# A change to a kernel

A Trainium2 kernel in raw Bass. Each change is traced through the code before it is run; then its result is given, and at the end why.

## The inputs

From the reference program:

~~~python
kernel_name = 'mk_rec_standalone_d1_rec_r8_165e10'
~~~

The reference program's inputs, by name, type and shape:

~~~text
r_dense_x: float32 [2048, 13]
r_sparse_off: int32 [26, 2048]
L0_rec_sparse_idx: int32 [26, 2048]
L0_rec_emb_tables: float32 [26, 12500, 64]
L0_rec_W_bot0: float32 [13, 512]
L0_rec_b_bot0: float32 [512]
L0_rec_W_bot1: float32 [512, 256]
L0_rec_b_bot1: float32 [256]
L0_rec_W_bot2: float32 [256, 64]
L0_rec_b_bot2: float32 [64]
L0_rec_W_top0: float32 [415, 512]
L0_rec_b_top0: float32 [512]
L0_rec_W_top1: float32 [512, 256]
L0_rec_b_top1: float32 [256]
L0_rec_W_top2: float32 [256, 1]
L0_rec_b_top2: float32 [1]
~~~

## The kernel

This version passes the check below.

~~~python
from contextlib import ExitStack
import concourse.bass as bass
from concourse import mybir
F32 = mybir.dt.float32
BF16 = mybir.dt.bfloat16
F16 = mybir.dt.float16
I32 = mybir.dt.int32
ALU = mybir.AluOpType
ACT = mybir.ActivationFunctionType
AX = mybir.AxisListType
P = 128
T = 26
FEA = T + 1
ROWS = 12500
D = 64
B = 2048
NB = B // P
HALF = B // 2
STEPS = 2 * NB - 1
DENSE, H0, H1 = 13, 512, 256
Y0, Y1 = 512, 256
CH = 256
NCH = B // CH
HCH = CH // 2
QUAD = 4
FPAD = 32
PAD = FPAD - FEA
NJ = (T - PAD + QUAD - 1) // QUAD
SUB = 4
UNITS = HCH // (SUB * QUAD)
GB = 2 * SUB * QUAD
BANK = 512
BEATS = 8
ROWS_LEFT = NB + NB // 2 - 1
LAG = NB - 2
def build(nc, off, idx, tables, xT, Wb0, bb0, Wb1, bb1, Wb2, bb2, Wt0, bt0, Wt1, bt1, Wt2, bt2, out):
    with ExitStack() as ctx:
        def sb(name, shape, dt=F32):
            return ctx.enter_context(nc.sbuf_tensor(name, shape, dt))
        def sem(name):
            return ctx.enter_context(nc.semaphore(name))
        featT = sb("featT", [P, FEA * HALF])
        wt0 = sb("wt0", [P, NJ, Y0])
        z = sb("z", [P, 2, NJ, 2, HCH])
        x_sb = sb("x_sb", [DENSE, B])
        still = sb("still", [P, 2, GB, FPAD])
        moving = sb("moving", [P, 2, GB // QUAD, 2, QUAD, T])
        NR = NB * D
        loop = sb("loop", [P, 2 * NR + 16 * P + NR])
        ge_lo = sb("ge_lo", [P, NB, P], BF16)
        eq_hi = sb("eq_hi", [P, NB, NB], BF16)
        lt_hi = sb("lt_hi", [P, NB, NB], BF16)
        lo_all = sb("lo_all", [P, (T + 1) * NB], F16)
        hi_all = sb("hi_all", [P, (T + 1) * NB], F16)
        lo_slot = sb("lo_slot", [P, NB])
        idx_all = sb("idx_all", [P, (T + 2) * NB], I32)
        idx_slot = sb("idx_slot", [P, 2, NB], I32)
        seg = sb("seg", [P, 2, NB])
        k_row = sb("k_row", [1, T * 32], I32)
        ident = sb("ident", [P, P])
        iota_l = sb("iota_l", [P, P], BF16)
        ones = sb("ones", [P, P], BF16)
        zeros = sb("zeros", [P, P], BF16)
        iota_h = sb("iota_h", [P, NB])
        bag_base = sb("bag_base", [P, NB])
        wt2 = sb("wt2", [P, Y1 // P])
        bias = sb("bias", [P, 16])
        cb0, cb1, cb2, ct0, ct1, ct2 = 0, 4, 6, 7, 11, 13
        def parts(tile, *widths):
            at, found = 0, []
            for w in widths:
                found.append(tile[:, at:at + w])
                at += w
            return found
        rows, member, pooled = parts(loop, 2 * NR, 16 * P, NR)
        rows = rows.rearrange("p (a r) -> p a r", a=2)
        member = member.rearrange("p (s b) -> p s b", b=P)
        top0, top1, wt1, y_out = parts(loop, Y0 // P * CH, Y1 // P * CH, Y0 // P * Y1, 2 * CH)
        top0 = top0.rearrange("p (m c) -> p m c", c=CH)
        top1 = top1.rearrange("p (m c) -> p m c", c=CH)
        wt1 = wt1.rearrange("p (k n) -> p k n", n=Y1)
        early = z[:, :, :, :, :].rearrange("p s n h b -> p (s n h b)")
        wb0, wb1, wb2, hid0 = parts(early, H0, H0 // P * H1, H1 // P * D, H0 // P * CH)
        hid1 = still[:, :, :, :].rearrange("p s b f -> p (s b f)")[:, 0:H1 // P * CH]
        wb1 = wb1.rearrange("p (k n) -> p k n", n=H1)
        wb2 = wb2.rearrange("p (k n) -> p k n", n=D)
        hid0 = hid0.rearrange("p (m c) -> p m c", c=CH)
        hid1 = hid1.rearrange("p (m c) -> p m c", c=CH)
        wb0 = wb0[0:DENSE, :]
        late = featT[:, (FEA - 8) * HALF:]
        TN = T * NB
        PW = STEPS + LAG
        (thr_raw, thr_i, lo_i, hi_i, idx_raw, idx_base, passed, block_end, k_of_step, k_int, off0, thr) = parts(
            late, B, TN, TN, TN, TN, TN, (NB - 1) * PW, NB, 32, 32, 1, B + 1)
        thr_raw, thr_i, lo_i, hi_i, idx_raw, idx_base, k_int = (
            x.bitcast(I32) for x in (thr_raw, thr_i, lo_i, hi_i, idx_raw, idx_base, k_int))
        thr_raw, passed, k_of_step, k_int, off0, thr = (x[0:T, :] for x in (thr_raw, passed, k_of_step, k_int, off0, thr))
        ps = ctx.enter_context(nc.psum_tensor("ps", [P, 8 * BANK], F32))
        def bank(n, k=1):
            return ps[:, n * BANK:(n + k) * BANK]
        COUNTS = bank(3)[:, 0:NB]
        ACC = (0, 4)
        off_in, idx_in, w_in, x_in = sem("off_in"), sem("idx_in"), sem("w_in"), sem("x_in")
        top_in = sem("top_in")
        consts_ready = sem("consts_ready")
        pool_step = sem("pool_step")
        dve_step = sem("dve_step")
        idx_ready = sem("idx_ready")
        thr_ready = sem("thr_ready")
        thr_turned = sem("thr_turned")
        digit_ready = sem("digit_ready")
        hot_ready = sem("hot_ready")
        counts_ready = sem("counts_ready")
        seg_ready = sem("seg_ready")
        kint_ready = sem("kint_ready")
        krow_in = sem("krow_in")
        slot_ready = sem("slot_ready")
        rows_in = [[sem(f"rows_in_{par}{h}") for h in "ab"] for par in ("even_", "odd_")]
        member_ready = sem("member_ready")
        member_used = sem("member_used")
        acc_read = sem("acc_read")
        turned = sem("turned")
        turned_read = sem("turned_read")
        mlp_made = sem("mlp_made")
        mlp_read = sem("mlp_read")
        zeros_ready = sem("zeros_ready")
        staged = sem("staged")
        gram_made = sem("gram_made")
        gram_act = sem("gram_act")
        gram_dve = sem("gram_dve")
        spare_act = sem("spare_act")
        spare_dve = sem("spare_dve")
        x_placed = sem("x_placed")
        top_made = sem("top_made")
        top_read = sem("top_read")
        out_done = [sem("out_done_a"), sem("out_done_b")]
        pool_held, dve_held, pe_held = sem("pool_held"), sem("dve_held"), sem("pe_held")
        block = ctx.enter_context(nc.Block())
        def stair_registers(engine_type, t):
            _, ks = nc.values_load_multi_w_load_instructions(
                k_row[0:1, bass.ds(t * 32, STEPS)], engines=(engine_type,), min_val=0, max_val=NB - 1,
                skip_runtime_bounds_check_because="k is a count of at most 15 blocks")
            return [nc.s_assert_within(k, max(0, s - NB + 1), min(NB - 1, s),
                                       skip_runtime_bounds_check_because="the staircase stays within the blocks")
                    for s, k in enumerate(ks)]
        def beat_steps(u):
            return range(4 * u, min(4 * u + 4, STEPS))
        def each_chunk(engine, do):
            do(0, 0, True, False)
            with engine.Fori(0, NCH // 2 - 1) as i:
                do(2 * i + 1, 1, False, False)
                do(2 * i + 2, 0, False, False)
            do(NCH - 1, 1, False, True)
        def copy_unit(eng, copy, cs, spare, done, c, slot, u):
            unit, par, col = UNITS * c + u, u % 2, u * SUB * QUAD
            eng.wait_ge(gram_made, unit + 5)
            banks = ps[:, (4 + 2 * par) * BANK:(6 + 2 * par) * BANK].rearrange("p (g h j) -> p h g j", h=2, g=SUB)
            def z_of(bag):
                return z[:, slot, :, :, col + bag:col + SUB * QUAD:QUAD].rearrange("p n h g -> p h g n")
            for bag in cs:
                last = copy(z_of(bag)[0:FPAD], banks[32 * bag:32 * bag + 32, :, :, bag * T:bag * T + NJ])
            last.then_inc(spare, 1)
            for m in (1, 2, 3, 0):
                if m == 0:
                    eng.wait_ge(spare, unit + 1)
                r = FPAD if m else FEA
                n = len(range(1 + PAD + m, FEA, QUAD))
                for bag in cs:
                    first = bag * T + PAD + m
                    last = copy(z_of(bag)[32 * m:32 * m + r, :, :, 0:n],
                                banks[32 * bag:32 * bag + r, :, :, first:first + (n - 1) * QUAD + 1:QUAD])
            last.then_inc(done, 1)
        def bags_of(at, rows_of, first, end):
            return featT[rows_of, first * HALF:end * HALF].rearrange("p (f b) -> p b f", b=HALF)[
                :, bass.ds(at, GB)]
        def stage_still(copy, at, slot, first, end):
            copy(still[:, slot, :, first:end], bags_of(at, slice(0, P), first, end))
            if first == 0:
                copy(still[:, slot, :, FEA:], bags_of(at, slice(0, P), 0, PAD))
        def stage_moving(copy, at, slot, half, first, end):
            first = max(first, 1)
            rows_of = slice(D * half, D * half + D)
            return copy(moving[rows_of, slot, :, half, :, first - 1:end - 1],
                        bags_of(at, rows_of, first, end).rearrange("p (g b) f -> p g b f", b=QUAD))
        def gram_unit(c, u):
            pe, unit = nc.tensor, UNITS * c + u
            if u % 2 == 0:
                pe.wait_ge(staged, UNITS // 2 * c + (u // 2 + 1))
            pe.wait_ge(gram_act, unit + 1)
            pe.wait_ge(gram_dve, unit + 1)
            slot = u // 2 % 2
            for g in range(SUB):
                group = SUB * (u % 2) + g
                at = (4 + 2 * (u % 2)) * BANK + 2 * P * g
                last = pe.matmul(ps[:, at:at + 2 * P].rearrange("p (h j) -> p h j", h=2)[:, :, 0:QUAD * T],
                                 still[:, slot, QUAD * group:QUAD * (group + 1)].rearrange("p b f -> p (b f)"),
                                 moving[:, slot, group].rearrange("p h b f -> p h (b f)"), start=True, stop=True)
            last.then_inc(gram_made, 1)
        MLP_FROM = T // 2 - NCH
        MLP_TILES = (0, 1, 2, 3), (4, 5, 6)
        @block.sync
        def _(sp):
            sp.dma_start(idx_raw, idx).then_inc(idx_in, 16)
            sp.dma_start(thr_raw, off).then_inc(off_in, 16)
            sp.dma_start(x_sb[:, :], xT).then_inc(x_in, 16)
            sp.dma_start(wb0, Wb0).then_inc(x_in, 16)
            sp.dma_start(wb1, Wb1.rearrange("(k p) n -> p k n", p=P)).then_inc(x_in, 16)
            sp.dma_start(wb2, Wb2.rearrange("(k p) n -> p k n", p=P)).then_inc(x_in, 16)
            for col, vec, n, w in ((cb0, bb0, H0, P), (cb1, bb1, H1, P), (cb2, bb2, D, D),
                                   (ct0, bt0, Y0, P), (ct1, bt1, Y1, P), (ct2, bt2, 1, 1)):
                sp.dma_start(bias[0:w, col:col + n // w], vec).then_inc(w_in, 16)
            sp.dma_start(wt2[:, :], Wt2).then_inc(w_in, 16)
            sp.dma_start(wt0[:, :, :], Wt0).then_inc(w_in, 16)
            sp.wait_ge(kint_ready, 1)
            sp.dma_start(k_row[0:1, :].rearrange("a (t s) -> a t s", t=T), k_int).then_inc(krow_in, 16)
            sp.wait_ge(turned_read, T + 2)
            sp.dma_start(wt1, Wt1.rearrange("(k p) n -> p k n", p=P)).then_inc(top_in, 16)
            answer = out.rearrange("a (h c b) -> a c h b", h=2, c=NCH)
            for c in range(NCH):
                sp.wait_ge(top_read, 7 * (c + 2))
                sp.dma_start(answer[:, c], y_out[0:1, (c % 2) * CH:(c % 2 + 1) * CH].rearrange(
                    "a (h b) -> a h b", h=2)).then_inc(out_done[c % 2], 16)
            for done in out_done:
                sp.wait_ge(done, 16 + 16 * NCH // 2)
        W_IN = 8 * 16
        @block.gpsimd
        def _(pool):
            g = nc.gpsimd
            small = dict(channel_multiplier=0, allow_small_or_imprecise_dtypes=True)
            g.iota(idx_base, [[ROWS, T], [0, NB]], base=0, channel_multiplier=0).then_inc(consts_ready, 1)
            g.memset(ident[:, :], 0.0).then_inc(pool_step, 1)
            pool.wait_ge(pool_step, 1)
            g.affine_select(out=ident[:, :], in_=ident[:, :], compare_op=ALU.not_equal, fill=1.0, base=0,
                            pattern=[[-1, P]], channel_multiplier=1).then_inc(consts_ready, 1)
            g.iota(block_end, [[P, NB]], base=P, **small).then_inc(consts_ready, 1)
            g.iota(iota_l[:, :], [[1, P]], base=0, **small).then_inc(consts_ready, 1)
            g.iota(iota_h[:, :], [[1, NB]], base=0, **small).then_inc(consts_ready, 1)
            g.iota(bag_base[:, :], [[P, NB]], base=0, **small).then_inc(consts_ready, 1)
            g.memset(ones[:, :], 1.0).then_inc(consts_ready, 1)
            g.memset(zeros[:, :], 0.0).then_inc(consts_ready, 1)
            table_rows = tables.rearrange("t r d -> (t r) d")
            with pool.Fori(0, T // 2) as it:
                for par in range(2):
                    for h in range(2):
                        pool.wait_ge(slot_ready, 4 * it + 2 * par + h + 1)
                        pool.sem_inc(pool_held, 1)
                        for k in range(h * NB // 2, (h + 1) * NB // 2):
                            g.indirect_dma_start(
                                rows[:, par, k * D:(k + 1) * D], None, table_rows,
                                bass.IndirectOffsetOnAxis(ap=idx_slot[:, par, k:k + 1], axis=0),
                            ).then_inc(rows_in[par][h], 16)
            g.memset(moving[0:D, :, :, 1], 0.0).then_inc(pool_step, 1)
            g.memset(moving[D:P, :, :, 0], 0.0).then_inc(pool_step, 1)
            pool.wait_ge(pool_step, 3)
            pool.wait_ge(mlp_read, 7 * NCH + 1)
            g.memset(z[32:D, :, NJ - 1], 0.0).then_inc(zeros_ready, 1)
        CONSTS = 8
        @block.vector
        def _(dve):
            v = nc.vector
            chain = [0]
            def link(ins):
                chain[0] += 1
                ins.then_inc(dve_step, 1)
                dve.wait_ge(dve_step, chain[0])
            dve.wait_ge(idx_in, 16)
            dve.wait_ge(consts_ready, 1)
            v.memset(idx_all[:, TN:], 0)
            v.tensor_tensor(idx_all[:, 0:TN], idx_raw, idx_base, ALU.add).then_inc(idx_ready, 1)
            v.memset(pooled, 0.0).then_inc(acc_read, 1)
            dve.wait_ge(off_in, 16)
            v.memset(lo_all[:, TN:], 0.0)
            v.memset(hi_all[:, TN:], 0.0)
            v.memset(thr[:, 0:1], 0.0)
            v.memset(thr[:, B:B + 1], float(B))
            v.tensor_copy(off0, thr_raw[:, 0:1])
            link(v.tensor_copy(thr[:, 1:B], thr_raw[:, 1:B]))
            s = B // 2
            while s:
                n = B // (2 * s)
                mid = thr[:, s:s + (n - 1) * 2 * s + 1:2 * s]
                left = thr[:, 0:(n - 1) * 2 * s + 1:2 * s]
                right = thr[:, 2 * s:2 * s + (n - 1) * 2 * s + 1:2 * s]
                link(v.tensor_tensor(mid, mid, left, ALU.max))
                link(v.tensor_tensor(mid, mid, right, ALU.min))
                s //= 2
            link(v.tensor_scalar(off0, off0, 0.0, None, ALU.max))
            v.tensor_tensor(thr[:, 0:1], off0, thr[:, 1:2], ALU.min).then_inc(thr_ready, 1)
            dve.wait_ge(consts_ready, CONSTS)
            table = passed.rearrange("p (k j) -> p k j", k=NB - 1)
            v.memset(table[:, :, 0:LAG + 1], 0.0)
            v.memset(table[:, :, LAG + NB:], 1.0)
            starts = thr[:, P:B:P].rearrange("p (k j) -> p k j", k=1).broadcast_to([T, NB - 1, NB - 1])
            ends = block_end[0:T, 0:NB - 1].rearrange("p (k j) -> p k j", j=1).broadcast_to([T, NB - 1, NB - 1])
            link(v.tensor_tensor(table[:, :, LAG + 1:LAG + NB], starts, ends, ALU.is_ge))
            diagonal = passed[:, LAG:LAG + (NB - 1) * (PW - 1)].rearrange("p (k s) -> p s k", k=NB - 1)
            v.memset(k_int, 0)
            link(v.tensor_reduce(k_of_step[:, 0:STEPS], diagonal[:, 0:STEPS, :], AX.X, ALU.add))
            v.tensor_copy(k_int[:, 0:STEPS], k_of_step[:, 0:STEPS]).then_inc(kint_ready, 1)
            dve.wait_ge(thr_turned, 1)
            link(v.tensor_copy(thr_i.rearrange("p (t c) -> p c t", t=T),
                               bank(0)[:, 0:TN].rearrange("p (c t) -> p c t", t=T)))
            link(v.tensor_scalar(lo_i, thr_i, P - 1, None, ALU.bitwise_and))
            link(v.tensor_scalar(hi_i, thr_i, 7, None, ALU.arith_shift_right))
            link(v.tensor_copy(lo_all[:, 0:TN], lo_i))
            link(v.tensor_copy(hi_all[:, 0:TN], hi_i))
            def digits(t):
                hi = hi_all[:, bass.ds(t * NB, NB)].rearrange("p (c h) -> p c h", h=1).broadcast_to([P, NB, NB])
                io = iota_h[:, :].rearrange("p (c h) -> p c h", c=1).broadcast_to([P, NB, NB])
                v.tensor_tensor(eq_hi[:, :, :], hi, io, ALU.is_equal)
                v.tensor_tensor(lt_hi[:, :, :], hi, io, ALU.is_lt)
                v.tensor_copy(lo_slot[:, :], lo_all[:, bass.ds(t * NB, NB)]).then_inc(digit_ready, 1)
                dve.wait_ge(digit_ready, t + 1)
                dve.sem_inc(dve_held, 1)
            def low_digit(c):
                return v.tensor_scalar(ge_lo[:, c, :], iota_l[:, :], lo_slot[:, c:c + 1], None, ALU.is_ge)
            def find_seg(par, t):
                dve.wait_ge(counts_ready, t + 1)
                v.tensor_scalar(seg[:, par, :], COUNTS, -1.0, None, ALU.add).then_inc(seg_ready, 1)
            digits(0)
            for c in range(NB):
                last = low_digit(c)
            last.then_inc(hot_ready, 1)
            find_seg(0, 0)
            def table_sums(par, t):
                ks = stair_registers(mybir.EngineType.DVE, t)
                dve.wait_ge(seg_ready, t + 1)
                dve.sem_inc(dve_held, 1)
                for u in range(BEATS):
                    s1 = beat_steps(u)[-1]
                    seen = STEPS * t + STEPS + (s1 - 16) + 1 if s1 >= 16 else STEPS * t + min(s1 + 16, STEPS - 1) + 1
                    dve.wait_ge(member_used, seen)
                    dve.sem_inc(dve_held, 1)
                    for s in beat_steps(u):
                        last = v.tensor_scalar(member[:, s % 16, :], iota_l[:, :], bag_base[:, bass.ds(ks[s] * -1 + s, 1)],
                                               seg[:, par, bass.ds(ks[s], 1)], ALU.add, ALU.is_equal)
                    last.then_inc(member_ready, 1)
                    if u == 0:
                        digits(t + 1)
                    for c in range(4 * u, min(4 * u + 4, NB)):
                        last = low_digit(c)
                    if u == 3:
                        last.then_inc(hot_ready, 1)
                find_seg(1 - par, t + 1)
            dve.wait_ge(krow_in, 16)
            with dve.Fori(0, T // 2) as it:
                for par in range(2):
                    table_sums(par, 2 * it + par)
            def stage(at, slot, first=0, end=FEA):
                stage_still(v.tensor_copy, at, slot, first, end)
                for half in range(2):
                    last = stage_moving(v.tensor_copy, at, slot, half, first, end)
                if end == FEA:
                    last.then_inc(staged, 1)
            dve.wait_ge(mlp_read, 7 * NCH + 1)
            dve.wait_ge(turned_read, T + 1)
            for batch in range(2):
                stage(GB * batch, batch, 0, T)
            dve.wait_ge(turned_read, T + 2)
            for batch in range(2):
                stage(GB * batch, batch, T)
            def chunk(c, slot, first, last):
                if not first:
                    dve.wait_ge(top_made, 7 * c - 3)
                for u in range(UNITS):
                    if u % 2 == 0 and not (first and u == 0) and not (last and u == UNITS - 2):
                        dve.wait_ge(gram_made, UNITS * c + u + 4)
                        stage(HCH * c + GB * (u // 2 + 1), (u // 2 + 1) % 2)
                    copy_unit(dve, v.tensor_copy, (3,), spare_dve, gram_dve, c, slot, u)
            each_chunk(dve, chunk)
        @block.scalar
        def _(act):
            a = nc.scalar
            def hand_indices(par, t, h):
                w = NB // 2
                a.copy(idx_slot[:, par, h * w:(h + 1) * w],
                       idx_all[:, bass.ds(t * NB + h * w, w)]).then_inc(slot_ready, 1)
            def mlp_tile(c, half, i):
                act.wait_ge(mlp_made, 7 * c + 7 * NCH // 2 * half + i + 1)
                src = bank(6 + i % 2)[:, 0:CH]
                if i < 4:
                    a.activation(hid0[:, i, :], src, ACT.Relu, bias=bias[:, cb0 + i:cb0 + i + 1]).then_inc(mlp_read, 1)
                elif i < 6:
                    a.activation(hid1[:, i - 4, :], src, ACT.Relu,
                                 bias=bias[:, cb1 + i - 4:cb1 + i - 3]).then_inc(mlp_read, 1)
                else:
                    a.activation(featT[D * half:D * half + D, bass.ds(c * CH, CH)], src[0:D, :],
                                 ACT.Relu, bias=bias[0:D, cb2:cb2 + 1]).then_inc(mlp_read, 1)
            def copy_turned(par, t):
                act.wait_ge(turned, t + 1)
                a.copy(featT[:, bass.ds(t * HALF, HALF)], bank(ACC[par], 2)).then_inc(turned_read, 1)
            def table(par, t, tile=None):
                tiles = MLP_TILES[par] if tile else ()
                for i in tiles[:1]:
                    tile(i)
                copy_turned(1 - par, t)
                for i in tiles[1:3]:
                    tile(i)
                act.wait_ge(member_used, t * STEPS + STEPS + ROWS_LEFT)
                hand_indices(par, t + 2, 0)
                for i in tiles[3:]:
                    tile(i)
                act.wait_ge(member_used, t * STEPS + 2 * STEPS)
                hand_indices(par, t + 2, 1)
                a.copy(pooled.rearrange("p (j h d) -> p h j d", h=2, d=D),
                       bank(ACC[par], 2).rearrange("p (h j d) -> p h j d", h=2, d=D)).then_inc(acc_read, 1)
            act.wait_ge(idx_ready, 1)
            for par in range(2):
                for h in range(2):
                    hand_indices(par, par, h)
            act.wait_ge(w_in, W_IN)
            act.wait_ge(thr_turned, 1)
            with act.Fori(0, MLP_FROM) as it:
                for par in range(2):
                    table(par, 2 * it + par)
            for half in range(2):
                with act.Fori(0, NCH // 2) as c:
                    for par in range(2):
                        table(par, 2 * c + (2 * MLP_FROM + NCH * half + par), lambda i: mlp_tile(c, half, i))
            copy_turned(1, T)
            def top_tile(c, slot, i):
                act.wait_ge(top_made, 7 * c + i + 8)
                if i < 4:
                    a.activation(top0[:, i, :], bank(i)[:, 0:CH], ACT.Relu,
                                 bias=bias[:, ct0 + i:ct0 + i + 1]).then_inc(top_read, 1)
                elif i < 6:
                    a.activation(top1[:, i - 4, :], bank(i - 4)[:, 0:CH], ACT.Relu,
                                 bias=bias[:, ct1 + i - 4:ct1 + i - 3]).then_inc(top_read, 1)
                else:
                    act.wait_ge(out_done[slot], 8 * c + (16 - 8 * slot))
                    a.activation(y_out[0:1, slot * CH:(slot + 1) * CH], bank(2)[0:1, 0:CH], ACT.Sigmoid,
                                 bias=bias[0:1, ct2:ct2 + 1]).then_inc(top_read, 1)
            def chunk(c, slot, first, last):
                if not first:
                    act.wait_ge(top_made, 7 * c - 3)
                for u in range(UNITS):
                    copy_unit(act, a.copy, (0, 1, 2), spare_act, gram_act, c, slot, u)
                    if u == UNITS - 2:
                        for half in range(2):
                            x = a.copy(z[D:P, slot, NJ - 1, half, :],
                                       featT[D * half:D * half + D, bass.ds(c * HCH, HCH)])
                        x.then_inc(x_placed, 1)
                    if u and not first:
                        top_tile(c - 1, 1 - slot, u - 1)
            each_chunk(act, chunk)
            for i in range(7):
                top_tile(NCH - 1, 1, i)
        @block.tensor
        def _(pe):
            mm = nc.tensor.matmul
            pe.sem_inc(member_used, STEPS)
            pe.sem_inc(turned_read, 1)
            pe.sem_inc(mlp_read, 1)
            pe.sem_inc(gram_made, 4)
            pe.sem_inc(gram_act, 2)
            pe.sem_inc(gram_dve, 2)
            pe.sem_inc(top_made, 7)
            pe.sem_inc(top_read, 7)
            pe.sem_inc(out_done[0], 16)
            pe.sem_inc(out_done[1], 16)
            pe.wait_ge(consts_ready, CONSTS)
            pe.wait_ge(thr_ready, 1)
            for c in range(NB):
                last = nc.tensor.transpose(bank(0)[:, c * T:(c + 1) * T], thr[:, c * P:(c + 1) * P], ident[0:T, 0:T])
            last.then_inc(thr_turned, 1)
            def count(t):
                pe.wait_ge(hot_ready, t + 1)
                for c in range(NB):
                    mm(COUNTS, ones[:, :], lt_hi[:, c, :], start=(c == 0), stop=False)
                for c in range(NB):
                    last = mm(COUNTS, ge_lo[:, c, :], eq_hi[:, c, :], start=False, stop=(c == NB - 1))
                last.then_inc(counts_ready, 1)
            count(0)
            def top_tile(c, slot, i):
                zc = z[:, slot].rearrange("p n h b -> p n (h b)")
                if i == 0:
                    pe.wait_ge(x_placed, c + 1)
                    pe.wait_ge(gram_act, UNITS * c + (UNITS + 2))
                    pe.wait_ge(gram_dve, UNITS * c + (UNITS + 2))
                if i < 4:
                    pe.wait_ge(top_read, 7 * c + (5, 6, 7, 4)[i])
                    dst = bank(i)[:, 0:CH]
                    pairs = [(wt0[:, n, i * P:(i + 1) * P], zc[:, n]) for n in range(NJ)]
                else:
                    pe.wait_ge(top_read, 7 * c + (11, 11, 13)[i - 4])
                    if i < 6:
                        dst = bank(i - 4)[:, 0:CH]
                        pairs = [(wt1[:, k, (i - 4) * P:(i - 3) * P], top0[:, k, :]) for k in range(Y0 // P)]
                    else:
                        dst = bank(2)[0:1, 0:CH]
                        pairs = [(wt2[:, k:k + 1], top1[:, k, :]) for k in range(Y1 // P)]
                for k, (weights, columns) in enumerate(pairs):
                    last = mm(dst, weights, columns, start=(k == 0), stop=(k == len(pairs) - 1))
                last.then_inc(top_made, 1)
            def mlp_tile(c, half, i):
                n7 = 7 * c + 7 * NCH // 2 * half
                pe.wait_ge(mlp_read, n7 + (1, 1, 2, 3, 5, 5, 7)[i])
                if i < 4:
                    pe.sem_inc(pe_held, 1)
                dst = bank(6 + i % 2)[:, 0:CH]
                if i < 4:
                    mm(dst, wb0[:, i * P:(i + 1) * P], x_sb[:, bass.ds(half * HALF + c * CH, CH)],
                       start=True, stop=True).then_inc(mlp_made, 1)
                elif i < 6:
                    for k in range(H0 // P):
                        last = mm(dst, wb1[:, k, (i - 4) * P:(i - 3) * P], hid0[:, k, :],
                                  start=(k == 0), stop=(k == H0 // P - 1))
                    last.then_inc(mlp_made, 1)
                else:
                    for k in range(H1 // P):
                        last = mm(dst[0:D, :], wb2[:, k, :], hid1[:, k, :], start=(k == 0), stop=(k == H1 // P - 1))
                    last.then_inc(mlp_made, 1)
            def turn(par, t):
                pe.wait_ge(acc_read, t + 1)
                for j in range(NB // 2):
                    last = nc.tensor.transpose(bank(ACC[par], 2)[:, j * P:(j + 1) * P],
                                               pooled[:, j * P:(j + 1) * P], ident[:, :])
                last.then_inc(turned, 1)
            def table(par, it, t, tile=None):
                ks = stair_registers(mybir.EngineType.PE, t)
                acc = ACC[par]
                pe.wait_ge(turned_read, t + 1)
                for h in range(2):
                    mm(bank(acc + h)[:, 0:D], zeros[:, :], zeros[:, 0:D], start=True, stop=False, skip_group_check=True)
                pe.wait_ge(rows_in[par][0], 128 * it + 128)
                for u in range(BEATS):
                    if u == 2:
                        turn(1 - par, t)
                        pe.wait_ge(rows_in[par][1], 128 * it + 128)
                    pe.wait_ge(member_ready, t * BEATS + u + 1)
                    for s in beat_steps(u):
                        mm(ps[:, bass.ds(ks[s] * -D + (s * D + acc * BANK), D)], member[:, s % 16, :],
                           rows[:, par, bass.ds(ks[s] * D, D)], start=False, stop=(s == STEPS - 1),
                           skip_group_check=True).then_inc(member_used, 1)
                    if u == 5:
                        count(t + 1)
                    if tile and u % 2 == 0 and u // 2 < len(MLP_TILES[par]):
                        tile(MLP_TILES[par][u // 2])
            pe.wait_ge(krow_in, 16)
            pe.wait_ge(x_in, 64)
            pe.wait_ge(w_in, W_IN)
            with pe.Fori(0, MLP_FROM) as it:
                for par in range(2):
                    table(par, it, 2 * it + par)
            for half in range(2):
                it0 = MLP_FROM + NCH // 2 * half
                with pe.Fori(0, NCH // 2) as c:
                    for par in range(2):
                        table(par, c + it0, 2 * c + (2 * it0 + par), lambda i: mlp_tile(c, half, i))
            turn(1, T)
            pe.wait_ge(zeros_ready, 1)
            def chunk(c, slot, first, last):
                for u in range(UNITS):
                    gram_unit(c, u)
                    if u and not first:
                        top_tile(c - 1, 1 - slot, u - 1)
                if first:
                    pe.wait_ge(top_in, 16)
            each_chunk(pe, chunk)
            for i in range(7):
                top_tile(NCH - 1, 1, i)
_INS = ["off", "idx", "tables", "xT", "Wb0", "bb0", "Wb1", "bb1", "Wb2", "bb2", "Wt0", "bt0", "Wt1", "bt1", "Wt2", "bt2"]
def kernel(r_dense_x, r_sparse_off, L0_rec_sparse_idx, L0_rec_emb_tables, L0_rec_W_bot0, L0_rec_b_bot0,
           L0_rec_W_bot1, L0_rec_b_bot1, L0_rec_W_bot2, L0_rec_b_bot2, L0_rec_W_top0, L0_rec_b_top0,
           L0_rec_W_top1, L0_rec_b_top1, L0_rec_W_top2, L0_rec_b_top2):
    import numpy as np
    import concourse.bacc as bacc
    from concourse.bass_utils import run_bass_kernel_spmd as run
    def column(vec, w):
        return np.ascontiguousarray(np.asarray(vec).reshape(-1, w).T)
    w0 = np.asarray(L0_rec_W_top0)
    wt0 = np.zeros((P, NJ, Y0), w0.dtype)
    row = D
    for i in range(FEA):
        for j in range(i + 1, FEA):
            n, m = divmod(j - 1 - PAD, QUAD)
            at = (32 * m + i, n) if j > PAD else (FEA + i, j - 1)
            wt0[at] = w0[row]
            row += 1
    wt0[D:P, NJ - 1] = w0[0:D]
    data = {
        "off": np.asarray(r_sparse_off),
        "idx": np.ascontiguousarray(np.asarray(L0_rec_sparse_idx).reshape(T, NB, P).transpose(2, 0, 1).reshape(P, T * NB)),
        "tables": np.asarray(L0_rec_emb_tables),
        "xT": np.ascontiguousarray(np.asarray(r_dense_x).T),
        "Wb0": np.asarray(L0_rec_W_bot0), "bb0": column(L0_rec_b_bot0, P),
        "Wb1": np.asarray(L0_rec_W_bot1), "bb1": column(L0_rec_b_bot1, P),
        "Wb2": np.asarray(L0_rec_W_bot2), "bb2": column(L0_rec_b_bot2, D),
        "Wt0": wt0, "bt0": column(L0_rec_b_top0, P),
        "Wt1": np.asarray(L0_rec_W_top1), "bt1": column(L0_rec_b_top1, P),
        "Wt2": column(L0_rec_W_top2, P), "bt2": column(L0_rec_b_top2, 1),
    }
    nc = bacc.Bacc("TRN2", target_bir_lowering=False, num_devices=1)
    args = [nc.dram_tensor(n, data[n].shape, mybir.dt.from_np(data[n].dtype), kind="ExternalInput").ap() for n in _INS]
    out = nc.dram_tensor("out", (1, B), F32, kind="ExternalOutput").ap()
    build(nc, *args, out)
    result = run(nc, [data], core_ids=[0])
    return result.results[0]["out"].reshape(B)
~~~

## The check

Each version is built for the chip and then run in the instruction-level simulator with its race detector on. The run must end, and the outputs must be finite and agree with the reference within bounds. A version can fail by a data race, a semaphore race, a deadlock, NaN or inf, wrong values, a read of memory that it has not written, or a refusal by the build. The simulator fills memory that was never written with NaN and refuses most reads of bytes that still belong to an earlier tile.

## Change 1, to the kernel above

~~~diff
--- before.py
+++ after.py
@@ -43,6 +43,7 @@
         wt0 = sb("wt0", [P, NJ, Y0])
         z = sb("z", [P, 2, NJ, 2, HCH])
         x_sb = sb("x_sb", [DENSE, B])
+        hid1 = sb("hid1", [P, H1 // P, CH])
         still = sb("still", [P, 2, GB, FPAD])
         moving = sb("moving", [P, 2, GB // QUAD, 2, QUAD, T])
         NR = NB * D
@@ -81,11 +82,9 @@
         wt1 = wt1.rearrange("p (k n) -> p k n", n=Y1)
         early = z[:, :, :, :, :].rearrange("p s n h b -> p (s n h b)")
         wb0, wb1, wb2, hid0 = parts(early, H0, H0 // P * H1, H1 // P * D, H0 // P * CH)
-        hid1 = still[:, :, :, :].rearrange("p s b f -> p (s b f)")[:, 0:H1 // P * CH]
         wb1 = wb1.rearrange("p (k n) -> p k n", n=H1)
         wb2 = wb2.rearrange("p (k n) -> p k n", n=D)
         hid0 = hid0.rearrange("p (m c) -> p m c", c=CH)
-        hid1 = hid1.rearrange("p (m c) -> p m c", c=CH)
         wb0 = wb0[0:DENSE, :]
         late = featT[:, (FEA - 8) * HALF:]
         TN = T * NB
@@ -198,6 +197,7 @@
             last.then_inc(gram_made, 1)
         MLP_FROM = T // 2 - NCH
         MLP_TILES = (0, 1, 2, 3), (4, 5, 6)
+        LAST_TILES = (0, 1, 2, 3), (4,)
         @block.sync
         def _(sp):
             sp.dma_start(idx_raw, idx).then_inc(idx_in, 16)
@@ -252,6 +252,7 @@
             g.memset(moving[0:D, :, :, 1], 0.0).then_inc(pool_step, 1)
             g.memset(moving[D:P, :, :, 0], 0.0).then_inc(pool_step, 1)
             pool.wait_ge(pool_step, 3)
+            pool.sem_inc(zeros_ready, 1)
             pool.wait_ge(mlp_read, 7 * NCH + 1)
             g.memset(z[32:D, :, NJ - 1], 0.0).then_inc(zeros_ready, 1)
         CONSTS = 8
@@ -352,7 +353,6 @@
                     last = stage_moving(v.tensor_copy, at, slot, half, first, end)
                 if end == FEA:
                     last.then_inc(staged, 1)
-            dve.wait_ge(mlp_read, 7 * NCH + 1)
             dve.wait_ge(turned_read, T + 1)
             for batch in range(2):
                 stage(GB * batch, batch, 0, T)
@@ -389,8 +389,7 @@
             def copy_turned(par, t):
                 act.wait_ge(turned, t + 1)
                 a.copy(featT[:, bass.ds(t * HALF, HALF)], bank(ACC[par], 2)).then_inc(turned_read, 1)
-            def table(par, t, tile=None):
-                tiles = MLP_TILES[par] if tile else ()
+            def table(par, t, tiles=(), tile=None):
                 for i in tiles[:1]:
                     tile(i)
                 copy_turned(1 - par, t)
@@ -414,10 +413,15 @@
                 for par in range(2):
                     table(par, 2 * it + par)
             for half in range(2):
-                with act.Fori(0, NCH // 2) as c:
+                with act.Fori(0, NCH // 2 - half) as c:
                     for par in range(2):
-                        table(par, 2 * c + (2 * MLP_FROM + NCH * half + par), lambda i: mlp_tile(c, half, i))
+                        table(par, 2 * c + (2 * MLP_FROM + NCH * half + par), MLP_TILES[par],
+                              lambda i: mlp_tile(c, half, i))
+            for par in range(2):
+                table(par, T - 2 + par, LAST_TILES[par], lambda i: mlp_tile(NCH // 2 - 1, 1, i))
+            mlp_tile(NCH // 2 - 1, 1, 5)
             copy_turned(1, T)
+            mlp_tile(NCH // 2 - 1, 1, 6)
             def top_tile(c, slot, i):
                 act.wait_ge(top_made, 7 * c + i + 8)
                 if i < 4:
@@ -516,7 +520,7 @@
                     last = nc.tensor.transpose(bank(ACC[par], 2)[:, j * P:(j + 1) * P],
                                                pooled[:, j * P:(j + 1) * P], ident[:, :])
                 last.then_inc(turned, 1)
-            def table(par, it, t, tile=None):
+            def table(par, it, t, tiles=(), tile=None):
                 ks = stair_registers(mybir.EngineType.PE, t)
                 acc = ACC[par]
                 pe.wait_ge(turned_read, t + 1)
@@ -534,8 +538,8 @@
                            skip_group_check=True).then_inc(member_used, 1)
                     if u == 5:
                         count(t + 1)
-                    if tile and u % 2 == 0 and u // 2 < len(MLP_TILES[par]):
-                        tile(MLP_TILES[par][u // 2])
+                    if u % 2 == 0 and u // 2 < len(tiles):
+                        tile(tiles[u // 2])
             pe.wait_ge(krow_in, 16)
             pe.wait_ge(x_in, 64)
             pe.wait_ge(w_in, W_IN)
@@ -544,10 +548,14 @@
                     table(par, it, 2 * it + par)
             for half in range(2):
                 it0 = MLP_FROM + NCH // 2 * half
-                with pe.Fori(0, NCH // 2) as c:
+                with pe.Fori(0, NCH // 2 - half) as c:
                     for par in range(2):
-                        table(par, c + it0, 2 * c + (2 * it0 + par), lambda i: mlp_tile(c, half, i))
+                        table(par, c + it0, 2 * c + (2 * it0 + par), MLP_TILES[par], lambda i: mlp_tile(c, half, i))
+            for par in range(2):
+                table(par, T // 2 - 1, T - 2 + par, LAST_TILES[par], lambda i: mlp_tile(NCH // 2 - 1, 1, i))
+            mlp_tile(NCH // 2 - 1, 1, 5)
             turn(1, T)
+            mlp_tile(NCH // 2 - 1, 1, 6)
             pe.wait_ge(zeros_ready, 1)
             def chunk(c, slot, first, last):
                 for u in range(UNITS):
@@ -556,6 +564,7 @@
                         top_tile(c - 1, 1 - slot, u - 1)
                 if first:
                     pe.wait_ge(top_in, 16)
+                    pe.wait_ge(zeros_ready, 2)
             each_chunk(pe, chunk)
             for i in range(7):
                 top_tile(NCH - 1, 1, i)
~~~

### Trace

1. The diff in order.
- `hid1` becomes its own tile [P, 2, 256] F32, 2048 bytes per partition. The alias on `still` goes.
- `LAST_TILES = (0, 1, 2, 3), (4,)` is added.
- Pool adds `pool.sem_inc(zeros_ready, 1)` before its `mlp_read` wait, so the memset of `z` brings `zeros_ready` to 2.
- Vector loses `dve.wait_ge(mlp_read, 7 * NCH + 1)` ahead of the first staging.
- On Scalar and PE, `table` takes a tuple of tiles. The half-1 loop shrinks by one trip, tables 24 and 25 are unrolled with `LAST_TILES`, tile 5 goes before the turn or copy of table T, and tile 6 after it. Banks 6 and 7, `mlp_made`, `mlp_read`.
- PE adds `pe.wait_ge(zeros_ready, 2)` at the end of chunk 0.

2. Space. With NJ = 6: featT 110592, wt0 12288, z 12288, x_sb 8192, still 8192, moving 13312, loop 20480, ge_lo 4096 come to 189440 bytes. The remaining small tiles add about 9.7 KB, and `hid1` 2048, giving about 201 KB. The Trainium skill's SBUF page gives about 208 KiB usable, 212992 bytes. It fits with more than 5 KiB free.

3. Trip counts. NCH = 8 and MLP_FROM = 13 - 8 = 5. The first loops run it = 0..4; half 0 runs it = 5..8; half 1 has it0 = 9 and now c = 0..2, so it = 9..11. The unrolled part passes it = 12 and t = 24, 25. `rows_in` is awaited at 128*12+128 = 1664, and Pool gives 13*8*16 = 1664 per semaphore. `hand_indices(par, t + 2, ...)` reaches t = 27, inside the 28*16 columns of `idx_all`. No table is lost or doubled.

4. Do the moved tiles deadlock? For c = 3, half = 1, n7 = 21 + 28 = 49. PE runs tiles 0..3 in table 24, tile 4 in table 25 at u = 0, then tile 5, `turn(1, T)`, tile 6. Scalar runs tiles 0..3 around table 24, tile 4 ahead of `copy_turned(0, 25)`, then tile 5, `copy_turned(1, T)`, tile 6. Tile 4 on PE waits `mlp_read` 54, that is 1 + 49 + 4, which tile 3 on Scalar supplies. Scalar's tile 3 waits only for `mlp_made` 53 and `member_used` of table 24's own beats, both supplied by PE without needing tile 4. Tile 5 waits 54, tile 6 waits 56, and `turn(1, T)` waits `acc_read` 27, which Scalar gives at the end of table 25, before its tile 5. Everything advances.

5. Is `hid1` written before it is read? Scalar tiles 4 and 5 write both of its halves, and PE tile 6 waits `mlp_read` n7 + 7, which covers both. In the next chunk Scalar's tile 4 waits for `mlp_made` of that chunk's tile 4, which PE issues after the earlier tile 6. The separate name has all its bytes.

6. Removed Vector wait. What did it guard? First, `still` against the old alias, which is gone. Second, feature 0 of `featT`, written by tile 6. The two first stagings read columns 0..63 of feature 0, both halves; the delayed tile writes `bass.ds(3 * CH, CH)`, columns 768..1023. Columns 0..63 come from c = 0 of each half, on Scalar before `copy_turned(0, 25)`, whose increment takes `turned_read` to T + 1 = 27, and Vector waits for that. The skill's PSUM page calls Scalar's queue strict FIFO, and the writer is many instructions back. Later staging of columns 768 and up comes behind `gram_made` values that need Scalar's `gram_act`, hence its tile 6. This reader is covered.

7. `zeros_ready`. Could value 1 come from either increment? Pool issues `sem_inc`, then waits for `mlp_read` 57, then the memset; so 1 is always the first and 2 the second. The first comes after `pool.wait_ge(pool_step, 3)`, so both `moving` memsets have completed before any gram reads `moving`. That closes.

8. The late memset of `z[32:D, :, NJ - 1]` can now overlap chunk 0's copies. Slot 0's copies into partitions 32..63 use m = 1 with n = 5, words up to 4*256 + 255 = 1279; the memset covers 1280..1535 there. The x copy starts at partition 64. Slot 1's copies follow grams behind `zeros_ready` 2, as do the first top tiles. No overlap remains. The MLP weights under `z` are finished too: Scalar's copies come after its own tile 6, which awaited `mlp_made` 56; Vector's wait `gram_made` 5, posted by a matmul issued behind tile 6 on PE.

9. PSUM banks around tile 6. PE writes `bank(6 + i % 2)`, with i = 6 bank 6, columns 0..255, partitions 0..63. Scalar then reads `src[0:D, :]` from bank 6 and raises `mlp_read` to 57. `gram_unit(0, 1)` has `at = (4 + 2) * BANK + 2 * P * g`, so g = 0 writes bank 6 columns 0..103 and 128..231, all partitions, and g = 1 the same bank's upper half. Which wait stands between Scalar's read and that write?

10. PE's waits after tile 6, one at a time.
- `pe.wait_ge(zeros_ready, 1)`: now met by the `sem_inc` ahead of Pool's `mlp_read` wait, so it says nothing about 57. Before the change it did.
- `gram_unit(0, 0)`: `staged` 1, from Vector after `turned_read` T + 2 = 28. The 28th increment is `copy_turned(1, T)`, which Scalar issues before tile 6. It says nothing about tile 6.
- `gram_act` 1 and 2, `gram_dve` 1 and 2: met by PE's own starting increments of 2.
- `gram_unit(0, 1)` with u = 1 skips the `staged` wait.
PE's only other `mlp_read` wait is tile 6's own, at 56, before the matmul that produces the data.

11. Could an indirect chain exist? Only Pool waits for `mlp_read` 57, and its result reaches PE through `zeros_ready` 2, awaited after all eight grams of chunk 0. Scalar's first post-tile-6 signal is `spare_act`, then `gram_act` 3, awaited first by unit 2. Unit 1 therefore overwrites bank 6 with no order against Scalar's read of tile 6. Staging time may usually hide it, but nothing enforces it. The skill's PSUM page says that two engines on one bank and quadrant at once collide, and that semaphores must guard by bank.

12. Unit 0 uses banks 4 and 5, last read by `copy_turned(1, T)`, which `staged` covers. Tile 5's read of bank 7 is covered by tile 6's wait at 56. Bank 6 is the only gap.

13. Weighing: space, loop counts, `hid1`, `zeros_ready` and the `z` memset hold. The missing order between Scalar's ReLU read of bank 6 and gram unit 1 is present on every schedule, so a race detector should report it before any value is compared. The forecast is a data race on PSUM bank 6.

Verdict before the run: it fails with a data race (chance of passing: 5 in 100).

### Result

The version failed with a data race.

~~~text
PsumBankConflict: PSUM bank conflict (core 0): PE WRITE(ps) and the earlier Activation READ(ps) both use PSUM bank 6, partitions 0-31, and nothing orders them: the earlier instruction is Activation instruction #165 and engine PE is only synchronized with Activation instructions through #164.
Prior Instruction I-2319 : ACT Activation wait:S[mlp_made]>=56 out=[dt.float32@featT_set+1770240:[[27648, 64], [1, 256]]] in=[dt.float32@ps_set+3072:[[4096, 64], [1, 256]], dt.float32@bias_set+6:[[16, 64], [1, 1]], 1, 0] func=ActivationFunctionType.Relu  update:S[mlp_read]++1
Current Instruction I-8145 :  PE Matmult wait:S[gram_dve]>=2 out=[dt.float32@ps_set+3072:[[4096, 128], [128, 2], [1, 104]]] in=[dt.float32@moving_set+832:[[3328, 128], [1, 208]], dt.float32@still_set+512:[[2048, 128], [1, 128]]] start_tensor_calc=True stop_tensor_calc=True tile_size=(128, 128) tile_position=(0, 0) 
~~~

## Trying a fix

Steps 9 to 11 found this fault. The message's earlier read, `mlp_made` 56 in and `mlp_read` up one, is tile 6's ReLU on bank 6; the matmul writing `ps_set+3072` is `gram_unit(0, 1)`, g = 0. PE needs `mlp_read` 57 before that unit; unit 0 does not.

~~~diff
--- before.py
+++ after.py
@@ -560,4 +560,6 @@
             def chunk(c, slot, first, last):
                 for u in range(UNITS):
+                    if first and u == 1:
+                        pe.wait_ge(mlp_read, 7 * NCH + 1)
                     gram_unit(c, u)
                     if u and not first:
~~~

The initial 1 and 56 tile reads make 57, the last supplied by Scalar's tile 6, so PE writes bank 6 only after that read. Scalar's tile 6 needs PE's `mlp_made` 56, issued before the grams, so no cycle forms. Unit 0 may still run ahead. The remaining risk is a second race that the first one hid, in the early staging of `featT` or the late memset of `z`; their ranges look disjoint. Chance of passing: 88 in 100.

The patched version passed the check.

The run confirms that `mlp_read` 57 before `gram_unit(0, 1)` orders bank 6, and that no second fault shows in the simulator; the patched version was not run on a chip. The patch cures the fault. Unit 0 may still overlap Scalar's tile 6, and only units 1 and up are held. The same wait ahead of `each_chunk(pe, chunk)` would also do, but would hold unit 0.

## Why change 1 failed

The deciding rule is the one that step 11 cites: guard a bank by semaphore, per bank and quadrant, whichever addresses are used. On a chip, a TensorE write meeting a ScalarE read there raises `PSUM_COLLISION` and mostly gives the reader wrong data. Whether the two would meet in time was not tested. Before the change, Pool's wait ahead of its single `zeros_ready` increment and Vector's removed wait ahead of `staged` each protected the read.

The trace in hindsight. The verdict before the run was right. Step 10 decided it: it takes PE's waits after tile 6 one by one and finds none that reaches `mlp_read` 57. Step 9 had picked the right pair to test.

Step 4 is false in "waits only for `mlp_made` 53 and `member_used`": the Scalar queue also passes `turned` 25 before tile 3. PE supplies it in table 24 at u = 2, so no deadlock follows. Step 10 is false in "PE's only other `mlp_read` wait is tile 6's own": every call of `mlp_tile` waits on it, though 56 is the highest. Step 6 is incomplete in what the removed Vector wait guarded: it also held `staged`, and so every gram, behind Scalar's read of bank 6.

The pass of the patched version settles the doubts on space, `hid1`, the tile order and the `z` memset for the simulator.

To carry over. When an increment is added so that a semaphore's first value comes earlier, or a wait is removed, list every buffer and PSUM bank that the old order protected. Check that each access it protected is still ordered against the next access that conflicts with it.
